# A change to a kernel

A Trainium2 kernel in Tile. Each change is traced through the code before it is run; then its result is given, and at the end why.

## The inputs

From the reference program:

~~~python
kernel_name = 'mk_xattn_ffn_d2_seqx_r8_b64c0d'
~~~

The reference program's inputs, by name, type and shape:

~~~text
x: float32 [16, 128, 256]
fside_S2_0: float32 [128]
ctx_2048: float32 [16, 128, 256]
L0_xattn_k: float32 [16, 256]
L0_ffn_W: float32 [256, 256]
L0_ffn_bias: float32 [256]
L0_ffn_rw1: float32 [64, 256]
L0_ffn_rb1: float32 [64]
L0_ffn_rw2: float32 [32, 64]
L0_ffn_rb2: float32 [32]
L0_ffn_A: float32 [16, 16, 256]
L0_ffn_B: float32 [16, 256, 16]
L0_ffn_gates: float32 [16]
L1_xattn_wq: float32 [256, 256]
L1_xattn_bq: float32 [256]
L1_xattn_wkv: float32 [512, 256]
L1_xattn_bkv: float32 [512]
L1_xattn_wp: float32 [256, 256]
L1_xattn_bp: float32 [256]
L1_ffn_router_w: float32 [32, 256]
L1_ffn_expert_bias: float32 [32]
L1_ffn_gate_w: float32 [32, 128, 256]
L1_ffn_up_w: float32 [32, 128, 256]
L1_ffn_down_w: float32 [32, 256, 128]
L1_ffn_shared_gate_w: float32 [128, 256]
L1_ffn_shared_up_w: float32 [128, 256]
L1_ffn_shared_down_w: float32 [256, 128]
~~~

## The kernel

This version passes the check below. Parts that the changes do not touch are left out, as marked.

~~~python
from contextlib import ExitStack
import concourse.bass as bass
import concourse.tile as tile
from concourse import mybir
from concourse.masks import make_identity
from concourse._compat import with_exitstack
F32 = mybir.dt.float32
U32 = mybir.dt.uint32
I32 = mybir.dt.int32
ET = mybir.EngineType
AF = mybir.ActivationFunctionType
ALU = mybir.AluOpType
AX = mybir.AxisListType
P = 128
B = 16
S = 128
D = 256
NC2 = D // P
NH = 8
NF = S // NH
G = 4
NG = B // G
GT = G * S
E0, R0 = 16, 16
RH = 64
HEADS, DH = 16, 16
E1, TOPK, HID = 32, 4, 128
T = B * S
NDYN = T * TOPK // P - 1
NBLK = E1 + NDYN
RB = T // P
NRB = E1 * RB + 1
ZB = 4
EPS = 1e-5
ROUND = 12582912.0
@with_exitstack
def kernel_body(
    ctx: ExitStack,
# ... lines 39 to 54 left out
    wkvT,
    bk,
    bv,
    wp,
    bp,
    rwT,
    ebias,
    moe_w,
    out,
):
# ... lines 65 to 77 stand in the diff
        if flip[0]:
            V.tensor_copy(dst, src)
        else:
            A.copy(dst, src)
    ident = keep.tile([P, P], F32, name="ident")
    make_identity(nc, ident)
    flipped = keep.tile([P, P], F32, name="flipped")
    GP.memset(flipped, 0.0)
    GP.affine_select(
        out=flipped, in_=flipped, compare_op=ALU.not_equal, fill=1.0,
        base=1 - P, pattern=[[1, P]], channel_multiplier=1,
# ... lines 89 to 111 stand in the diff
        out=tri, in_=tri, compare_op=ALU.is_gt, fill=0.0,
        base=0, pattern=[[1, P]], channel_multiplier=-1,
    )
    ones = keep.tile([P, P], F32, name="ones")
    GP.memset(ones, 1.0)
    upto = keep.tile([E1, 2, E1], F32, name="upto")
    GP.memset(upto, 1.0)
    GP.affine_select(
        out=upto[:, 0, :], in_=upto[:, 0, :], compare_op=ALU.is_ge, fill=0.0,
        base=0, pattern=[[1, E1]], channel_multiplier=-1,
    )
    V.tensor_copy(upto[:, 1, :], ident[:E1, :E1])
    row0 = keep.tile([P, E1], F32, name="row0")
    V.tensor_scalar(row0, iota_f, float(T), None, ALU.mult)
    full = keep.tile([P, RB - 1], F32, name="full")
    V.tensor_scalar(full, iota_f[:, 1:RB], float(P), None, ALU.mult)
    part_u = keep.tile([P, 1], U32, name="part_u")
    GP.iota(part_u, pattern=[[0, 1]], base=0, channel_multiplier=1)
    part_f = keep.tile([P, 1], F32, name="part_f")
    V.tensor_copy(part_f, part_u)
    def layernorm_stats(src, n, pool, name):
        mv = pool.tile([P, n, 2], F32, tag="ln_mv", name=f"mv_{name}")
        for j in range(n):
# ... lines 135 to 161 stand in the diff
        sc = pool.tile([P, n], F32, tag="q_sc", name=f"sc_{name}")
        V.tensor_scalar(sc, am, 1.0 / 127.0, 1e-8, ALU.mult, ALU.max)
        rs = pool.tile([P, n], F32, tag="q_rs", name=f"rsc_{name}")
# ... lines 165 to 173 stand in the diff
    x1 = [keep.tile([P, G, D], F32, name=f"x1_{g}") for g in range(NG)]
    rows_i = [keep.tile([P, G, TOPK], I32, name=f"rows_{g}") for g in range(NG)]
    meta = keep.tile([P, B, TOPK, 2], F32, name="meta")
    hit = keep.tile([P, B, E1], F32, name="hit")
    before = keep.tile([P, B + 1, E1], F32, name="before")
    V.memset(before[:, 0, :], 0.0)
    result_u = keep.tile([P, B, TOPK], U32, name="result_u")
    GP.iota(result_u, pattern=[[P * TOPK, B], [1, TOPK]], base=0, channel_multiplier=TOPK)
    V.tensor_copy(meta[:, :, :, 0], result_u)
    mid_pool = tc.tile_pool(name="mid", bufs=1)
# ... lines 184 to 197 stand in the diff
            A.dma_start(cTf[:, :, cols], ctxT[:, cols].rearrange("(c p) t -> p c t", p=P))
        tt = cp.tile([P, NF, D], F32, name="tt")
        row = kpad.shape[1]
        for f in range(0, NF, 2):
            tr = cp.tile([P, 2, D], F32, tag="tr", name=f"tr_{f}", bufs=3)
            nc.sync.dma_start(tr, bass.AP(kpad.tensor, f * row, [[1, P], [row, 2], [1, D]]))
            pt = ps_c(f"ptt_{f}")
            PE.matmul(pt, flipped, tr.rearrange("p f l -> p (f l)"), start=True, stop=True)
            evacuate(tt[:, f : f + 2, :].rearrange("p f l -> p (f l)"), pt)
        skip_bc = cp.tile([P, S], F32, name="skip_bc")
        A.dma_start(skip_bc, skip.partition_broadcast(P))
        def load(src, shape, name, pool=keep, eng=None):
            t = pool.tile(shape, F32, name=name)
# ... lines 211 to 219 stand in the diff
        rb2_bc = load(rb2.partition_broadcast(P), [P, E0], "rb2_bc")
        gates_bc = load(gates.partition_broadcast(P), [P, E0], "gates_bc")
        at_sb = load(AT.rearrange(chunked, p=P), [P, NC2, E0 * R0], "at_sb")
        wt_sb = load(WT.rearrange(chunked, p=P), [P, NC2, D], "wt_sb")
        bt_sb = load(BT.rearrange(chunked, p=P), [P, NC2, D], "bt_sb")
        bias0_bc = load(bias0.partition_broadcast(P), [P, D], "bias0_bc")
        wq_sb = load(wq.rearrange(chunked, p=P), [P, NC2, D], "wq_sb", cp)
        wp_sb = load(wp.rearrange(chunked, p=P), [P, NC2, D], "wp_sb", cp)
        bq_sb = load(bq, [P, NC2], "bq_sb")
        bp_bc = load(bp.partition_broadcast(P), [P, D], "bp_bc")
        rw_sb = load(rwT.rearrange(chunked, p=P), [P, NC2, E1], "rw_sb")
# ... lines 231 to 239 stand in the diff
            rows = xs_dram[e * T : e * T + ZB * P]
            nc.sync.dma_start(
                rows.rearrange("(m p n) d -> p m (n d)", p=P, n=2),
                zero.unsqueeze(1).to_broadcast([P, ZB // 2, 2 * D]),
            )
        nc.sync.dma_start(xs_dram[E1 * T :], zero[:, :D])
        none = cp.tile([P, NRB // 9, 2], F32, name="none")
        GP.memset(none, 0.0)
        GP.memset(none[:, :, 0:1], float(2 * T * TOPK))
        nc.sync.dma_start(
            meta_dram.rearrange("(m p n) d -> p m (n d)", m=9, p=P),
            none.rearrange("p n d -> p (n d)").unsqueeze(1).to_broadcast([P, 9, NRB // 9 * 2]),
        )
        vT = cp.tile([P, NC2, B, S], F32, name="vT")
        for g in range(NG):
            xn = cp.tile([P, G, D], F32, tag="xn1", name=f"xn1_{g}", bufs=2)
            layernorm(xn, xs[g], G, cp, f"a{g}")
            transpose_pair(vT[:, :, g * G : (g + 1) * G, :], xn, f"v{g}")
        oT = cp.tile([P, NC2, B, S], F32, name="oT")
        cube = [P, HB, NH, NH]
        for hf in range(2):
            bs = slice(hf * HB, (hf + 1) * HB)
            for f in range(NF):
                ch = slice(f * NH, (f + 1) * NH)
                kv = []
                for c in range(NC2):
                    t = cp.tile([P, 512], F32, tag=f"kv{c}", name=f"kv{c}_{hf}_{f}", bufs=3)
                    GP.tensor_tensor(
# ... lines 268 to 287 left out
            for c in range(NC2):
                flat = [P, HB, S]
                t1 = cp.tile(flat, F32, tag="sk1", name=f"sk1_{hf}_{c}", bufs=1)
                GP.tensor_tensor(t1, vT[:, c, bs, :], cT[:, c, bs, :], ALU.mult)
                GP.tensor_tensor(t1, t1, skip_bc.unsqueeze(1).to_broadcast(flat), ALU.mult)
                sk = cp.tile([P, HB * NF], F32, tag="sk", name=f"sk_{hf}_{c}", bufs=2)
                V.tensor_reduce(
                    sk, t1.rearrange("p b (f i) -> p (b f) i", i=NH), AX.X, ALU.add
                )
                t2 = cp.tile([P, HB * NF, NH], F32, tag="sk2", name=f"sk2_{hf}_{c}", bufs=1)
                GP.tensor_tensor(
                    t2,
                    cT[:, c, bs, :].rearrange("p b (f j) -> p (b f) j", j=NH),
                    sk.unsqueeze(2).to_broadcast([P, HB * NF, NH]),
                    ALU.mult,
                )
                ov = oT[:, c, bs, :].rearrange("p b (f j) -> p (b f) j", j=NH)
                GP.tensor_tensor(ov, ov, t2, ALU.add)
            for b0 in range(hf * HB, (hf + 1) * HB, 2):
                po = ps_b(f"po_{b0}")
                pov = po.rearrange("p (j c l) -> p j c l", j=2, c=NC2)
                for j in range(2):
                    for c in range(NC2):
                        PE.transpose(pov[:, j, c, :], oT[:, c, b0 + j, :], ident)
                g, j0 = divmod(b0, G)
                V.tensor_tensor(
                    x1[g][:, j0 : j0 + 2, :],
                    xs[g][:, j0 : j0 + 2, :],
# ... lines 316 to 349 stand in the diff
        wqdT, wpdT = wdT
    sync_dep = mybir.DependencyInfo(mybir.DependencyClass.Sync, mybir.DependencyReason.DATA)
    scatters, metas, results = [], [], []
    def apart(ins, group, done):
        tc.declare_no_dep(ins, group=group, reason="disjoint rows")
        tc.add_to_no_dep_group(group, ins)
        done.append(ins)
# ... lines 357 to 367 stand in the diff
            iota_f[:, :n].unsqueeze(1).to_broadcast([P, G, n]),
# ... lines 369 to 395 stand in the diff
            PE.matmul(plv[:, j, :], hT[:, j * S : (j + 1) * S], rw2_sb, start=True, stop=True)
# ... lines 397 to 403 stand in the diff
        A.activation(e2, df, AF.Exp)
        c1 = gw.tile([P, G], F32, tag="c1", name=f"c1_{g}")
        V.tensor_scalar(c1, e2, 1.0, None, ALU.add)
        V.reciprocal(c1, c1)
        c2 = gw.tile([P, G], F32, tag="c2", name=f"c2_{g}")
        V.tensor_tensor(c2, e2, c1, ALU.mult)
        co = gw.tile(small, F32, tag="co", name=f"co_{g}")
        oh = gw.tile(small, F32, tag="oh0", name=f"oh0_{g}")
        onehot(co, ixf[:, :, 0], E0, "co")
        V.tensor_tensor(co, co, c1.unsqueeze(2).to_broadcast(small), ALU.mult)
# ... lines 414 to 420 stand in the diff
            for j in range(2):
                for c in range(NC2):
                    PE.matmul(
                        pa[:, j * D : (j + 1) * D], xT[:, c, j0 + j, :], at_sb[:, c, :],
                        start=(c == 0), stop=(c == NC2 - 1),
                    )
            wx = gw.tile([P, 2, E0, R0], F32, tag="wx", name=f"wx_{g}_{j0}")
# ... lines 428 to 436 stand in the diff
                    PE.matmul(o, xT[:, c, j0 + j, :], wt_sb[:, c, :], start=(c == 0), stop=False)
                for c in range(NC2):
                    PE.matmul(o, wxT[:, c, j, :], bt_sb[:, c, :], start=False, stop=(c == NC2 - 1))
            V.tensor_tensor(
# ... lines 441 to 529 stand in the diff
            for c in range(NC2):
                PE.matmul(
                    plv[:, j, :], xT4[:, c, j, :], rw_sb[:, c, :],
# ... lines 533 to 540 stand in the diff
        A.activation(e, z, AF.Abs)
        A.activation(e, e, AF.Exp, scale=-1.0)
        u = tmp("u")
# ... lines 544 to 554 stand in the diff
        V.scalar_tensor_tensor(z, z, 0.0, ln, ALU.max, ALU.add)
        sco = tmp("sco")
# ... lines 557 to 565 stand in the diff
        )
        tiles = slice(g * G, (g + 1) * G)
# ... lines 568 to 573 stand in the diff
        PE.matmul(prv, ones, before[:, tiles, :].rearrange("p j e -> p (j e)"), start=False, stop=True)
        row = tmp("row")
        V.tensor_tensor(
# ... lines 577 to 585 stand in the diff
            for k in range(TOPK):
                d = GP.indirect_dma_start(
                    out=xs_dram, in_=xn[:, j, :], in_offset=None,
# ... lines 589 to 598 stand in the diff
        V.tensor_tensor(
            meta[:, tiles, :, 1], share, sm.unsqueeze(2).to_broadcast([P, G, TOPK]), ALU.mult
        )
        for j in range(G):
            for k in range(TOPK):
                d = GP.indirect_dma_start(
                    out=meta_dram, in_=meta[:, g * G + j, k, :], in_offset=None,
# ... lines 606 to 639 stand in the diff
        n = yp.tile([E1, 1], F32, name="n_e", bufs=1)
        V.tensor_copy(n, pn[:E1, 0:1])
        over = yp.tile([E1, RB - 1], F32, name="over", bufs=1)
        V.tensor_scalar(over, full[:E1, :], n, None, ALU.is_lt)
        more = yp.tile([E1, 1], F32, name="more", bufs=1)
        V.tensor_reduce(more, over, AX.X, ALU.add)
        more_bc = yp.tile([E1, P], F32, name="more_bc", bufs=1)
        V.tensor_copy(more_bc, more.to_broadcast([E1, P]))
        pc = ps_c("pc")
        PE.matmul(pc[:, : 2 * E1], more_bc, upto.rearrange("p a e -> p (a e)"), start=True, stop=True)
        cm = yp.tile([P, 2, E1], F32, name="cm", bufs=1)
        V.tensor_copy(cm.rearrange("p a e -> p (a e)"), pc[:, : 2 * E1])
        past = yp.tile([P, E1], F32, name="past", bufs=1)
        V.tensor_scalar(past, cm[:, 0, :], part_f, None, ALU.is_le)
        er = yp.tile([P, 2], F32, name="er", bufs=1)
        V.tensor_reduce(er[:, 0:1], past, AX.X, ALU.add)
        V.tensor_tensor(past, past, cm[:, 1, :], ALU.mult)
        off = yp.tile([P, 1], F32, name="off", bufs=1)
        V.tensor_reduce(off, past, AX.X, ALU.add)
        V.scalar_tensor_tensor(off, off, -1.0, part_f, ALU.mult, ALU.add)
        V.tensor_scalar(off, off, 1.0, None, ALU.add)
        V.scalar_tensor_tensor(er[:, 1:2], er[:, 0:1], float(RB), off, ALU.mult, ALU.add)
        V.tensor_scalar(er[:, 1:2], er[:, 1:2], float(E1 * RB), None, ALU.min)
        V.tensor_scalar(er[:, 0:1], er[:, 0:1], float(E1 - 1), None, ALU.min)
        pe = ps_c("per")
        for i in range(2):
            PE.matmul(pe[0:1, i * P : (i + 1) * P], er[:, i : i + 1], ident, start=True, stop=True)
        table = yp.tile([1, 2, P], I32, name="table", bufs=1)
# ... lines 668 to 671 left out
    def row_table(block_i):
# ... lines 673 to 685 left out
        share = yp.tile([P, NBLK], F32, name="share", bufs=1)
        for i, dst in ((0, result_i), (1, share)):
# ... lines 688 to 698 left out
    def turn(b, xb):
        pt = ps_b(f"xbt_{b}")
# ... lines 701 to 705 left out
    def hidden(b, xbT, w):
        pgu = ps_a(f"pgu_{b}")
# ... lines 708 to 720 left out
        gu = yp.tile([P, 2, P], F32, tag="gu", name=f"gu_{b}", bufs=3)
# ... lines 722 to 728 left out
    def turn_hidden(b, hr):
        pt = ps_b(f"hbt_{b}")
        PE.transpose(pt[:, :P], hr, ident)
        hb = yp.tile([P, P], F32, tag="hbT", name=f"hbT_{b}", bufs=3)
        evacuate(hb, pt[:, :P])
        return hb
    def down(b, hb, w):
        pd = ps_c(f"pdb_{b}")
        PE.matmul(pd[:, :D], hb, w(up0, D), start=True, stop=True)
        yb = yp.tile([P, D], F32, tag="yb", name=f"yb_{b}", bufs=16)
        A.activation(yb, pd[:, :D], AF.Copy, scale=share[:, b : b + 1])
        d = GP.indirect_dma_start(
            out=ys_dram, in_=yb, in_offset=None,
            out_offset=bass.IndirectOffsetOnAxis(ap=result_i[:, b : b + 1], axis=0),
            bounds_check=T * TOPK - 1, oob_is_err=False,
        )
        apart(d.ins, "results", results)
    def combine(g):
        for j in range(g * G, (g + 1) * G):
            yg = yp.tile([P, TOPK * D], F32, tag="yg", name=f"yg_{j}", bufs=6)
            eng = nc.sync if j % 2 else nc.scalar
            ld = eng.dma_start(
                yg, ys_dram[j * P * TOPK : (j + 1) * P * TOPK].rearrange("(p k) d -> p (k d)", p=P)
            )
            after(ld.ins, results)
            E = GP if j % 3 == 2 else V
            E.tensor_tensor(yg[:, : 2 * D], yg[:, : 2 * D], yg[:, 2 * D :], ALU.add)
            E.tensor_tensor(yg[:, :D], yg[:, :D], yg[:, D : 2 * D], ALU.add)
            E.tensor_tensor(acc[g][:, j % G, :], acc[g][:, j % G, :], yg[:, :D], ALU.add)
            if j % 2:
# ... lines 759 to 776 stand in the diff
        return lambda at, n: wts[:, e, at : at + n]
    def further_weights(q):
        e = nc.values_load(
            table[0:1, 0, q : q + 1], engines=[ET.PE], min_val=0, max_val=E1 - 1,
            skip_runtime_bounds_check_because="a count of experts",
        )
        return lambda at, n: wts[:, bass.ds(e, 1), at : at + n].rearrange("p o n -> p (o n)")
    def row_block(q):
        rb = nc.values_load(
# ... lines 786 to 788 left out
        return bass.ds(rb, 1)
    LEAD, TURN, LAG = 8, 2, 3
    xbs, xbTs, hbs, ws = {}, {}, {}, {}
    for i in range(-LEAD, NBLK + LAG):
        b = i + LEAD
        if b < NBLK:
            xbs[b] = load_rows(b, slice(b * RB, b * RB + 1) if b < E1 else row_block(b - E1))
        b = i + TURN
        if 0 <= b < NBLK:
            xbTs[b] = turn(b, xbs.pop(b))
        if 0 <= i < NBLK:
            ws[i] = own_weights(i) if i < E1 else further_weights(i - E1)
            hbs[i] = hidden(i, xbTs.pop(i), ws[i])
        b = i - LAG + 1
        if E1 <= b < NBLK:
            hbs[b] = turn_hidden(b, hbs[b])
        b = i - LAG
        if 0 <= b < NBLK:
# ... lines 807 to 812 stand in the diff
        return np.asarray(i[name])
    k = a("L0_xattn_k")
    kpad = np.zeros((NF, P - 1 + D), k.dtype)
    kpad[:, P - 1 :] = k
    gu = np.stack([a("L1_ffn_gate_w"), a("L1_ffn_up_w")], 1)
    gus = np.stack([a("L1_ffn_shared_gate_w"), a("L1_ffn_shared_up_w")], 0)[None]
    gu = np.concatenate([gu, gus], 0)
    gu = gu.reshape(E1 + 1, 2, HID, NC2, P).transpose(0, 4, 3, 1, 2).reshape(E1 + 1, P, -1)
    dn = np.concatenate([a("L1_ffn_down_w"), a("L1_ffn_shared_down_w")[None]], 0)
    moe_w = np.concatenate([gu, dn.transpose(0, 2, 1)], 2)
# ... lines 823 to 825 left out
    return {
        "x": a("x"),
        "ctxT": a("ctx_2048").transpose(2, 0, 1).reshape(D, B * S),
        "kpad": kpad,
        "skip": a("fside_S2_0").reshape(1, S),
# ... lines 831 to 850 left out
def kernel(**inputs):
# ... lines 852 to 858 left out
    for name, v in _inputs(inputs).items():
        v = _np.ascontiguousarray(v)
        arrays[f"in_{name}_dram"] = v
        args.append(
            nc.dram_tensor(f"in_{name}_dram", v.shape, _mybir.dt.from_np(v.dtype), kind="ExternalInput").ap()
        )
    args.append(nc.dram_tensor("out_0_dram", (B, S, D), F32, kind="ExternalOutput").ap())
# ... lines 866 to 869 left out
~~~

## The check

Each version is built for the chip and then run in the instruction-level simulator with its race detector on. The run must end, and the outputs must be finite and agree with the reference within bounds. A version can fail by a data race, a semaphore race, a deadlock, NaN or inf, wrong values, a read of memory that it has not written, or a refusal by the build. The simulator fills memory that was never written with NaN and refuses most reads of bytes that still belong to an earlier tile. Tile gives a tile its slot at its first write; tiles of one tag take their slots in the order in which the code first writes them, while other ready work may be reordered; a deadlock over slots is found when the kernel is built.

## Change 1, to the kernel above

~~~diff
--- before.py
+++ after.py
@@ -65,13 +65,21 @@
     nc = tc.nc
     V, A, PE, GP = nc.vector, nc.scalar, nc.tensor, nc.gpsimd
     keep = ctx.enter_context(tc.tile_pool(name="keep", bufs=1))
-    ps = ctx.enter_context(tc.tile_pool(name="ps", bufs=2, space=bass.MemoryType.PSUM))
+    psum = {}
+    def open_psum(name, **banks):
+        if psum:
+            psum.pop("pool").__exit__(None, None, None)
+        pool = tc.tile_pool(name=name, bufs=1, space=bass.MemoryType.PSUM, reuse_waits="tile")
+        psum.update(pool=pool, tiles=pool.__enter__(), banks=banks)
+    def bank(tag, name):
+        return psum["tiles"].tile([P, 512], F32, tag=tag, name=name, bufs=psum["banks"][tag])
     def ps_a(name):
-        return ps.tile([P, 512], F32, tag="a", name=name, bufs=4)
+        return bank("a", name)
     def ps_b(name):
-        return ps.tile([P, 512], F32, tag="b", name=name, bufs=2)
+        return bank("b", name)
     def ps_c(name):
-        return ps.tile([P, 512], F32, tag="c", name=name, bufs=2)
+        return bank("c", name)
+    open_psum("ps_conv", a=4, b=2, c=2)
     flip = [0]
     def evacuate(dst, src):
         flip[0] ^= 1
@@ -87,25 +95,12 @@
         out=flipped, in_=flipped, compare_op=ALU.not_equal, fill=1.0,
         base=1 - P, pattern=[[1, P]], channel_multiplier=1,
     )
-    eps_t = keep.tile([P, 1], F32, name="eps_t")
-    GP.memset(eps_t, EPS)
+    minus_round = keep.tile([P, 1], F32, name="minus_round")
+    GP.memset(minus_round, -ROUND)
     iota_u = keep.tile([P, E1], U32, name="iota_u")
     GP.iota(iota_u, pattern=[[1, E1]], base=0, channel_multiplier=0)
     iota_f = keep.tile([P, E1], F32, name="iota_f")
     V.tensor_copy(iota_f, iota_u)
-    par = keep.tile([P, 2], F32, name="par")
-    V.tensor_reduce(
-        par[:, 0:1],
-        ident.rearrange("p (a two d) -> p two a d", two=2, d=DH)[:, 0],
-        AX.XY,
-        ALU.add,
-    )
-    V.tensor_reduce(
-        par[:, 1:2],
-        ident.rearrange("p (a two d) -> p two a d", two=2, d=DH)[:, 1],
-        AX.XY,
-        ALU.add,
-    )
     tri = keep.tile([P, P], F32, name="tri")
     GP.memset(tri, 1.0)
     GP.affine_select(
@@ -135,27 +130,29 @@
             st = pool.tile([P, 6], F32, tag="ln_st", name=f"st_{name}_{j}", bufs=4)
             V.bn_stats(st, src[:, j, :])
             V.bn_aggr(mv[:, j, :], st)
-        sd = pool.tile([P, n], F32, tag="ln_sd", name=f"sd_{name}")
-        A.activation(sd, mv[:, :, 1], AF.Sqrt, bias=eps_t)
         rs = pool.tile([P, n], F32, tag="ln_rs", name=f"rs_{name}")
-        V.reciprocal(rs, sd)
-        return mv, rs
+        V.tensor_scalar(rs, mv[:, :, 1], EPS, -0.5, ALU.add, ALU.pow)
+        nb = pool.tile([P, n], F32, tag="ln_nb", name=f"nb_{name}")
+        V.scalar_tensor_tensor(nb, mv[:, :, 0], -1.0, rs, ALU.mult, ALU.mult)
+        return rs, nb
+    def normalize(dst, src, n, rs, nb):
+        for j in range(n):
+            A.activation(
+                dst[:, j, :], src[:, j, :], AF.Identity, bias=nb[:, j : j + 1], scale=rs[:, j : j + 1]
+            )
     def layernorm(dst, src, n, pool, name):
-        mv, rs = layernorm_stats(src, n, pool, name)
-        for j in range(n):
-            V.tensor_scalar(
-                dst[:, j, :], src[:, j, :], mv[:, j, 0:1], rs[:, j : j + 1],
-                ALU.subtract, ALU.mult,
-            )
+        rs, nb = layernorm_stats(src, n, pool, name)
+        normalize(dst, src, n, rs, nb)
+    def transpose_two(dst, src, j0, name, copy=None):
+        pt = ps_b(f"pt_{name}_{j0}")
+        ptv = pt.rearrange("p (j c s) -> p j c s", j=2, c=NC2)
+        for j in range(2):
+            for c in range(NC2):
+                PE.transpose(ptv[:, j, c, :], src[:, j0 + j, c * P : (c + 1) * P], ident)
+        (copy or evacuate)(dst[:, :, j0 : j0 + 2, :].rearrange("p c j s -> p j c s"), ptv)
     def transpose_pair(dst, src, name):
-        n = src.shape[1]
-        for j0 in range(0, n, 2):
-            pt = ps_b(f"pt_{name}_{j0}")
-            ptv = pt.rearrange("p (j c s) -> p j c s", j=2, c=NC2)
-            for j in range(2):
-                for c in range(NC2):
-                    PE.transpose(ptv[:, j, c, :], src[:, j0 + j, c * P : (c + 1) * P], ident)
-            evacuate(dst[:, :, j0 : j0 + 2, :].rearrange("p c j s -> p j c s"), ptv)
+        for j0 in range(0, src.shape[1], 2):
+            transpose_two(dst, src, j0, name)
     def quantize(dst, src, n, pool, name):
         am = pool.tile([P, n], F32, tag="q_am", name=f"am_{name}")
         V.tensor_reduce(am, src, AX.X, ALU.max, apply_absolute_value=True)
@@ -165,9 +162,12 @@
         V.reciprocal(rs, sc)
         for j in range(n):
             V.tensor_scalar(dst[:, j, :], src[:, j, :], rs[:, j : j + 1], ROUND, ALU.mult, ALU.add)
-        V.tensor_scalar(dst, dst, ROUND + 127.0, ROUND - 127.0, ALU.min, ALU.max)
+        return sc
+    def unquantize(dst, n, sc):
         for j in range(n):
-            V.tensor_scalar(dst[:, j, :], dst[:, j, :], ROUND, sc[:, j : j + 1], ALU.subtract, ALU.mult)
+            V.tensor_scalar(
+                dst[:, j, :], dst[:, j, :], ROUND, sc[:, j : j + 1], ALU.subtract, ALU.mult
+            )
     xs_dram = tc.dram_tile([NRB * P, D], F32, name="xs_dram")
     meta_dram = tc.dram_tile([NRB * P, 2], F32, name="meta_dram")
     ys_dram = tc.dram_tile([T * TOPK, D], F32, name="ys_dram")
@@ -184,14 +184,16 @@
     mid = mid_pool.__enter__()
     kT = mid.tile([P, NC2, B * S], F32, name="kT")
     va = mid.tile([P, B, HEADS, DH + 1], F32, name="va")
+    cT = mid.tile([P, NC2, B, S], F32, name="cT")
+    cTf = cT.rearrange("p c b s -> p c (b s)")
+    wkv_sb = mid.tile([P, NC2, 2 * D], F32, name="wkv_sb")
+    bv_bc = mid.tile([P, D], F32, name="bv_bc")
     with tc.tile_pool(name="conv", bufs=1) as cp:
         xs = []
         for g in range(NG):
             t = cp.tile([P, G, D], F32, name=f"xs_{g}")
             nc.sync.dma_start(t, x[g * G : (g + 1) * G].rearrange("b s d -> s b d"))
             xs.append(t)
-        cT = cp.tile([P, NC2, B, S], F32, name="cT")
-        cTf = cT.rearrange("p c b s -> p c (b s)")
         HB = B // 2
         for hf in range(2):
             cols = slice(hf * HB * S, (hf + 1) * HB * S)
@@ -211,9 +213,9 @@
             (eng or nc.sync).dma_start(t, src)
             return t
         chunked = "(c p) o -> p c o"
-        wkv_sb = load(wkvT.rearrange(chunked, p=P), [P, NC2, 2 * D], "wkv_sb", cp)
+        nc.sync.dma_start(wkv_sb, wkvT.rearrange(chunked, p=P))
         bk_sb = load(bk, [P, NC2], "bk_sb")
-        bv_bc = load(bv.partition_broadcast(P), [P, D], "bv_bc", cp)
+        nc.sync.dma_start(bv_bc, bv.partition_broadcast(P))
         rw1_sb = load(rw1T.rearrange(chunked, p=P), [P, NC2, RH], "rw1_sb")
         rb1_sb = load(rb1, [RH, 1], "rb1_sb")
         rw2_sb = load(rw2T, [RH, E0], "rw2_sb")
@@ -231,9 +233,7 @@
         eb_bc = load(ebias.partition_broadcast(P), [P, E1], "eb_bc")
         rbg = keep.tile([P, E0], F32, name="rbg")
         GP.tensor_tensor(rbg, rb2_bc, gates_bc, ALU.add)
-        bqm = keep.tile([P, 2, NC2], F32, name="bqm")
-        for par_i in range(2):
-            V.tensor_scalar(bqm[:, par_i, :], bq_sb, par[:, par_i : par_i + 1], None, ALU.mult)
+        V.tensor_scalar(bk_sb, bk_sb, 0.25, None, ALU.mult)
         zero = cp.tile([P, 2 * D], F32, name="zero")
         GP.memset(zero, 0.0)
         for e in range(E1):
@@ -316,34 +316,10 @@
                     po.rearrange("p (j d) -> p j d", j=2),
                     ALU.add,
                 )
-        GP.memset(va, 1.0)
-        for t4 in range(NG):
-            cols = slice(t4 * GT, (t4 + 1) * GT)
-            for o in range(NC2):
-                pk = ps_c(f"pk_{t4}_{o}")
-                for c in range(NC2):
-                    PE.matmul(
-                        pk, wkv_sb[:, c, o * P : (o + 1) * P], cTf[:, c, cols],
-                        start=(c == 0), stop=(c == NC2 - 1),
-                    )
-                A.activation(kT[:, o, cols], pk, AF.Identity, bias=bk_sb[:, o : o + 1])
-            for b in range(t4 * G, (t4 + 1) * G):
-                pv = ps_c(f"pv_{b}")
-                for c in range(NC2):
-                    PE.matmul(
-                        pv[:, :D], cT[:, c, b, :], wkv_sb[:, c, D : 2 * D],
-                        start=(c == 0), stop=(c == NC2 - 1),
-                    )
-                V.tensor_tensor(
-                    va[:, b, :, 0:DH],
-                    pv[:, :D].rearrange("p (h d) -> p h d", d=DH),
-                    bv_bc.rearrange("p (h d) -> p h d", d=DH),
-                    ALU.add,
-                )
         wdT = []
         for nm, w in (("wq", wq_sb), ("wp", wp_sb)):
             wd = cp.tile([P, NC2, D], F32, tag="wd", name=f"{nm}_d", bufs=2)
-            quantize(wd, w, NC2, cp, nm)
+            unquantize(wd, NC2, quantize(wd, w, NC2, cp, nm))
             t = keep.tile([P, NC2, NC2, P], F32, name=f"{nm}_dT")
             transpose_pair(t, wd, nm)
             wdT.append(t.rearrange("p c o s -> p c (o s)"))
@@ -357,11 +333,15 @@
     def after(ins, done):
         for d in done:
             tc.add_manual_dep(ins, d.name, sync_dep, reason="rows of all")
-    at_pool = tc.tile_pool(name="at", bufs=2)
+    at_pool = tc.tile_pool(name="at", bufs=2, reuse_waits="tile")
     gw = at_pool.__enter__()
-    wsh = gw.tile([P, moe_w.shape[2]], F32, name="wsh", bufs=1)
+    rt_pool = tc.tile_pool(name="rt", bufs=2, side="right", reuse_waits="tile")
+    rt = rt_pool.__enter__()
+    GP.memset(va, 1.0)
+    wsh = rt.tile([P, moe_w.shape[2]], F32, name="wsh", bufs=1)
     nc.sync.dma_start(wsh, moe_w[E1])
     acc = x1
+    open_psum("ps_groups", s=3, b=2, v=1, c=2)
     def onehot(dst, idx, n, name):
         V.tensor_tensor(
             dst,
@@ -369,27 +349,58 @@
             idx.unsqueeze(2).to_broadcast([P, G, n]),
             ALU.is_equal,
         )
-    def top8(src, name):
-        mx = gw.tile([P, G, 8], F32, tag="mx", name=f"mx_{name}")
-        ix = gw.tile([P, G, 8], U32, tag="ix", name=f"ix_{name}")
+    def top8(src, name, pool):
+        mx = pool.tile([P, G, 8], F32, tag="mx", name=f"mx_{name}")
+        ix = pool.tile([P, G, 8], U32, tag="ix", name=f"ix_{name}")
         for j in range(G):
             V.max(mx[:, j, :], src[:, j, :])
             V.max_index(ix[:, j, :], mx[:, j, :], src[:, j, :])
-        ixf = gw.tile([P, G, 8], F32, tag="ixf", name=f"ixf_{name}")
+        ixf = pool.tile([P, G, 8], F32, tag="ixf", name=f"ixf_{name}")
         V.tensor_copy(ixf, ix)
         return mx, ixf
-    def lora_ffn(g):
+    def keys_values(t4):
+        cols = slice(t4 * GT, (t4 + 1) * GT)
+        for o in range(NC2):
+            pk = ps_c(f"pk_{t4}_{o}")
+            for c in range(NC2):
+                PE.matmul(
+                    pk, wkv_sb[:, c, o * P : (o + 1) * P], cTf[:, c, cols],
+                    start=(c == 0), stop=(c == NC2 - 1),
+                )
+            A.activation(kT[:, o, cols], pk, AF.Identity, bias=bk_sb[:, o : o + 1], scale=0.25)
+            yield
+        for b in range(t4 * G, (t4 + 1) * G):
+            pv = ps_c(f"pv_{b}")
+            for c in range(NC2):
+                PE.matmul(
+                    pv[:, :D], cT[:, c, b, :], wkv_sb[:, c, D : 2 * D],
+                    start=(c == 0), stop=(c == NC2 - 1),
+                )
+            V.tensor_tensor(
+                va[:, b, :, 0:DH],
+                pv[:, :D].rearrange("p (h d) -> p h d", d=DH),
+                bv_bc.rearrange("p (h d) -> p h d", d=DH),
+                ALU.add,
+            )
+            yield
+    def prepare(g):
         xn = gw.tile([P, G, D], F32, tag="xn", name=f"xn2_{g}")
-        layernorm(xn, x1[g], G, gw, f"b{g}")
+        rs, nb = layernorm_stats(x1[g], G, gw, f"b{g}")
+        yield
+        normalize(xn, x1[g], G, rs, nb)
         GP.tensor_tensor(x1[g], x1[g], bias0_bc.unsqueeze(1).to_broadcast([P, G, D]), ALU.add)
+        yield
         xT = gw.tile([P, NC2, G, S], F32, tag="xT", name=f"xT2_{g}")
-        transpose_pair(xT, xn, f"f{g}")
+        for j0 in range(0, G, 2):
+            transpose_two(xT, xn, j0, f"f{g}", A.copy)
+            yield
         xTf = xT.rearrange("p c j s -> p c (j s)")
         ph = ps_c(f"ph_{g}")
         for c in range(NC2):
             PE.matmul(ph[:RH, :], rw1_sb[:, c, :], xTf[:, c, :], start=(c == 0), stop=(c == NC2 - 1))
         hT = gw.tile([RH, GT], F32, tag="hT", name=f"hT_{g}", bufs=1)
         A.activation(hT, ph[:RH, :], AF.Silu, bias=rb1_sb)
+        yield
         pl = ps_c(f"pl_{g}")
         plv = pl[:, : G * E0].rearrange("p (j e) -> p j e", j=G)
         for j in range(G):
@@ -397,7 +408,9 @@
         small = [P, G, E0]
         lg = gw.tile(small, F32, tag="lg0", name=f"lg0_{g}")
         V.tensor_tensor(lg, plv, rbg.unsqueeze(1).to_broadcast(small), ALU.add)
-        mx, ixf = top8(lg, f"r{g}")
+        yield
+        mx, ixf = top8(lg, f"r{g}", gw)
+        yield
         df = gw.tile([P, G], F32, tag="df", name=f"df_{g}")
         V.tensor_tensor(df, mx[:, :, 1], mx[:, :, 0], ALU.subtract)
         e2 = gw.tile([P, G], F32, tag="e2", name=f"e2_{g}")
@@ -414,7 +427,9 @@
         onehot(oh, ixf[:, :, 1], E0, "oh")
         V.tensor_tensor(oh, oh, c2.unsqueeze(2).to_broadcast(small), ALU.mult)
         V.tensor_tensor(co, co, oh, ALU.add)
+        yield
         x2 = gw.tile([P, G, D], F32, tag="x2", name=f"x2_{g}")
+        wxs = {}
         for j0 in range(0, G, 2):
             pa = ps_c(f"pa_{g}_{j0}")
             pav = pa.rearrange("p (j e r) -> p j e r", j=2, e=E0)
@@ -428,9 +443,12 @@
             V.tensor_tensor(
                 wx, pav, co[:, j0 : j0 + 2, :].unsqueeze(3).to_broadcast([P, 2, E0, R0]), ALU.mult
             )
+            wxs[j0] = wx
+            yield
+        for j0 in range(0, G, 2):
             wxT = gw.tile([P, NC2, 2, S], F32, tag="wxT", name=f"wxT_{g}_{j0}")
-            transpose_pair(wxT, wx.rearrange("p j e r -> p j (e r)"), f"w{g}_{j0}")
-            pf = ps_a(f"pf_{g}_{j0}")
+            transpose_two(wxT, wxs[j0].rearrange("p j e r -> p j (e r)"), 0, f"w{g}_{j0}", A.copy)
+            pf = ps_c(f"pf_{g}_{j0}")
             for j in range(2):
                 o = pf[:, j * D : (j + 1) * D]
                 for c in range(NC2):
@@ -441,89 +459,129 @@
                 x2[:, j0 : j0 + 2, :], x1[g][:, j0 : j0 + 2, :],
                 pf.rearrange("p (j d) -> p j d", j=2), ALU.add,
             )
-        return x2
-    def attention(g, x2):
+            yield
         xn = gw.tile([P, G, D], F32, tag="xn", name=f"xn3_{g}")
         layernorm(xn, x2, G, gw, f"c{g}")
         GP.tensor_tensor(x2, x2, bp_bc.unsqueeze(1).to_broadcast([P, G, D]), ALU.add)
-        xd = gw.tile([P, G, D], F32, tag="xd", name=f"xd_{g}", bufs=1)
-        quantize(xd, xn, G, gw, f"x{g}")
+        yield
+        sc = quantize(xn, xn, G, gw, f"x{g}")
+        yield
+        unquantize(xn, G, sc)
         xT = gw.tile([P, NC2, G, S], F32, tag="xT", name=f"xT3_{g}")
-        transpose_pair(xT, xd, f"q{g}")
-        xTf = xT.rearrange("p c j s -> p c (j s)")
-        qm = gw.tile([P, 2, NC2, GT], F32, tag="qm", name=f"qm_{g}", bufs=1)
+        for j0 in range(0, G, 2):
+            transpose_two(xT, xn, j0, f"q{g}", A.copy)
+        yield
+        qT = gw.tile([P, NC2, GT], F32, tag="qT", name=f"qT_{g}")
         for o in range(NC2):
             pq = ps_c(f"pq_{g}_{o}")
             for c in range(NC2):
                 PE.matmul(
-                    pq, wqdT[:, c, o * P : (o + 1) * P], xTf[:, c, :],
+                    pq, wqdT[:, c, o * P : (o + 1) * P], xT[:, c].rearrange("p j s -> p (j s)"),
                     start=(c == 0), stop=(c == NC2 - 1),
                 )
-            for i in range(2):
+            A.activation(qT[:, o, :], pq, AF.Identity, bias=bq_sb[:, o : o + 1])
+        ready[g] = qT, x2
+        yield
+    ready = {}
+    NKB = 2
+    kblk = [gw.tile([P, NC2, NH, S], F32, name=f"kblk_{i}", bufs=1) for i in range(NKB)]
+    for t in kblk:
+        GP.memset(t, 0.0)
+    def spread_keys(b):
+        for h in range(NH):
+            rows = slice(h * DH, (h + 1) * DH)
+            nc.sync.dma_start(kblk[b % NKB][rows, :, h, :], kT[rows, :, b * S : (b + 1) * S])
+    def attention():
+        n_steps = 4 * B
+        exs, pts, eTs, pvs, ods, scs = {}, {}, {}, {}, {}, {}
+        for b in range(NKB):
+            spread_keys(b)
+        for n in range(n_steps + 7):
+            if n < n_steps:
+                b, r = divmod(n, 4)
+                g, j = divmod(b, G)
+                qT = ready[g][0]
+                sc = bank("s", f"s_{n}")
+                PE.matmul(
+                    sc, qT[:, r // 2, j * S : (j + 1) * S],
+                    kblk[b % NKB][:, r // 2, (r % 2) * 4 : (r % 2) * 4 + 4, :].rearrange("p h m -> p (h m)"),
+                    start=True, stop=True,
+                )
+                if r == 3 and b + NKB < B:
+                    spread_keys(b + NKB)
+                scv = sc.rearrange("p (a m) -> p a m", a=4)
+                nm = gw.tile([P, 4], F32, tag="nm", name=f"nm_{n}", bufs=4)
+                V.tensor_reduce(nm, scv, AX.X, ALU.max, negate=True)
+                ex = gw.tile([P, 4, S], F32, tag="ex", name=f"ex_{n}", bufs=4)
+                for a in range(4):
+                    A.activation(ex[:, a, :], scv[:, a, :], AF.Exp, bias=nm[:, a : a + 1])
+                exs[n] = ex
+            m = n - 2
+            if 0 <= m < n_steps:
+                ex = exs.pop(m)
+                pt = ps_b(f"pe_{m}")
+                for a in range(4):
+                    PE.transpose(pt[:, a * S : (a + 1) * S], ex[:, a, :], ident)
+                eT = gw.tile([P, 4, S], F32, tag="eT", name=f"eT_{m}", bufs=3)
+                A.copy(eT.rearrange("p a n -> p (a n)"), pt)
+                eTs[m] = eT
+            m = n - 3
+            if 0 <= m < n_steps:
+                b, r = divmod(m, 4)
+                if r == 0:
+                    pvs[b] = bank("v", f"pav_{b}")
+                eT = eTs.pop(m)
+                pov = pvs[b][:, : HEADS * (DH + 1)].rearrange("p (h d) -> p h d", d=DH + 1)
+                for a in range(4):
+                    h = r * 4 + a
+                    PE.matmul(pov[:, h, :], eT[:, a, :], va[:, b, h, :], start=True, stop=True)
+                if r == 3:
+                    rd = gw.tile([P, HEADS], F32, tag="rd", name=f"rd_{b}")
+                    V.reciprocal(rd, pov[:, :, DH])
+                    ob = gw.tile([P, 1, D], F32, tag="ob", name=f"ob_{b}")
+                    V.tensor_tensor(
+                        ob.rearrange("p one (h d) -> p (one h) d", d=DH), pov[:, :, 0:DH],
+                        rd.unsqueeze(2).to_broadcast([P, HEADS, DH]), ALU.mult,
+                    )
+                    ods[b] = gw.tile([P, 1, D], F32, tag="od", name=f"od_{b}")
+                    scs[b] = quantize(ods[b], ob, 1, gw, f"o{b}")
+                    pvs.pop(b)
+            m = n - 5
+            if 0 <= m < n_steps and m % 4 == 3:
+                b = m // 4
+                od = ods.pop(b)
+                pt = ps_b(f"pot_{b}")
+                for c in range(NC2):
+                    PE.transpose(pt[:, c * P : (c + 1) * P], od[:, 0, c * P : (c + 1) * P], ident)
+                oTb = gw.tile([P, NC2, S], F32, tag="oTb", name=f"oTb_{b}")
                 A.activation(
-                    qm[:, i, o, :], pq, AF.Identity,
-                    bias=bqm[:, i, o : o + 1], scale=par[:, i : i + 1],
-                )
-        for j in range(G):
-            b = g * G + j
-            tok = slice(j * S, (j + 1) * S)
-            mem = slice(b * S, (b + 1) * S)
-            sc = [ps_a(f"s_{b}_{r}") for r in range(4)]
-            for o in range(NC2):
-                for i in range(2):
-                    at = o * 2 + i
-                    for r in range(4):
-                        rows = slice(32 * r, 32 * r + 32)
-                        PE.matmul(
-                            sc[r][:, at * S : (at + 1) * S],
-                            qm[rows, i, o, tok], kT[rows, o, mem],
-                            start=True, stop=True,
-                        )
-            nm = gw.tile([P, 4, 4], F32, tag="nm", name=f"nm_{b}")
-            po = ps_c(f"pav_{b}")
-            pov = po[:, : HEADS * (DH + 1)].rearrange("p (h d) -> p h d", d=DH + 1)
-            for r in range(4):
-                scv = sc[r].rearrange("p (a m) -> p a m", a=4)
-                V.tensor_reduce(nm[:, r, :], scv, AX.X, ALU.max, negate=True)
-                V.tensor_scalar(nm[:, r, :], nm[:, r, :], 0.25, None, ALU.mult)
-                ex = gw.tile([P, 4, S], F32, tag="ex", name=f"ex_{b}_{r}", bufs=4)
-                for at in range(4):
-                    A.activation(
-                        ex[:, at, :], scv[:, at, :], AF.Exp, bias=nm[:, r, at : at + 1], scale=0.25
+                    oTb.rearrange("p c n -> p (c n)"), pt[:, :D], AF.Identity, bias=minus_round
+                )
+                ods[b] = oTb
+            m = n - 6
+            if 0 <= m < n_steps and m % 4 == 3:
+                b = m // 4
+                g, j = divmod(b, G)
+                oTb = ods.pop(b)
+                pp = ps_c(f"pp_{b}")
+                for c in range(NC2):
+                    PE.matmul(
+                        pp[:, :D], oTb[:, c, :], wpdT[:, c, :], start=(c == 0), stop=(c == NC2 - 1)
                     )
-                pt = ps_b(f"pe_{b}_{r}")
-                for at in range(4):
-                    PE.transpose(pt[:, at * S : (at + 1) * S], ex[:, at, :], ident)
-                eT = gw.tile([P, 4, S], F32, tag="eT", name=f"eT_{b}_{r}", bufs=3)
-                evacuate(eT.rearrange("p a n -> p (a n)"), pt)
-                for at in range(4):
-                    h = (at // 2) * 8 + 2 * r + at % 2
-                    PE.matmul(pov[:, h, :], eT[:, at, :], va[:, b, h, :], start=True, stop=True)
-            rd = gw.tile([P, HEADS], F32, tag="rd", name=f"rd_{b}")
-            V.reciprocal(rd, pov[:, :, DH])
-            ob = gw.tile([P, 1, D], F32, tag="ob", name=f"ob_{b}")
-            V.tensor_tensor(
-                ob.rearrange("p one (h d) -> p (one h) d", d=DH), pov[:, :, 0:DH],
-                rd.unsqueeze(2).to_broadcast([P, HEADS, DH]), ALU.mult,
-            )
-            od = gw.tile([P, 1, D], F32, tag="od", name=f"od_{b}")
-            quantize(od, ob, 1, gw, f"o{b}")
-            pt = ps_b(f"pot_{b}")
-            for c in range(NC2):
-                PE.transpose(pt[:, c * P : (c + 1) * P], od[:, 0, c * P : (c + 1) * P], ident)
-            oTb = gw.tile([P, NC2, S], F32, tag="oTb", name=f"oTb_{b}")
-            evacuate(oTb.rearrange("p c n -> p (c n)"), pt[:, :D])
-            pp = ps_c(f"pp_{b}")
-            for c in range(NC2):
-                PE.matmul(
-                    pp[:, :D], oTb[:, c, :], wpdT[:, c, :], start=(c == 0), stop=(c == NC2 - 1)
-                )
-            V.tensor_tensor(acc[g][:, j, :], x2[:, j, :], pp[:, :D], ALU.add)
-    def moe_router(g):
-        xn = gw.tile([P, G, D], F32, tag="xn", name=f"xn4_{g}")
-        layernorm(xn, acc[g], G, gw, f"d{g}")
-        xT4 = gw.tile([P, NC2, G, S], F32, tag="xT", name=f"xT4_{g}")
-        transpose_pair(xT4, xn, f"m{g}")
+                V.scalar_tensor_tensor(
+                    acc[g][:, j, :], pp[:, :D], scs.pop(b), ready[g][1][:, j, :], ALU.mult, ALU.add
+                )
+            yield
+    xT4s = {}
+    def route(g):
+        xn = rt.tile([P, G, D], F32, tag="xn4", name=f"xn4_{g}")
+        rs, nb = layernorm_stats(acc[g], G, rt, f"d{g}")
+        normalize(xn, acc[g], G, rs, nb)
+        yield
+        xT4 = xT4s[g] = rt.tile([P, NC2, G, S], F32, tag="xT4", name=f"xT4_{g}")
+        for j0 in range(0, G, 2):
+            transpose_two(xT4, xn, j0, f"m{g}", A.copy)
+            yield
         pl = ps_c(f"pr_{g}")
         plv = pl[:, : G * E1].rearrange("p (j e) -> p j e", j=G)
         for j in range(G):
@@ -533,8 +591,8 @@
                     start=(c == 0), stop=(c == NC2 - 1),
                 )
         shape = [P, G, E1]
-        def tmp(name, bufs=1):
-            return gw.tile(shape, F32, tag=name, name=f"{name}_{g}", bufs=bufs)
+        def tmp(name):
+            return rt.tile(shape, F32, tag=name, name=f"{name}_{g}", bufs=1)
         z = tmp("z")
         V.tensor_copy(z, plv)
         e = tmp("e")
@@ -544,22 +602,26 @@
         V.tensor_scalar(u, e, 1.0, None, ALU.add)
         ln = tmp("ln")
         A.activation(ln, u, AF.Ln)
+        yield
         V.tensor_scalar(u, u, 1.0, None, ALU.subtract)
         one = tmp("one")
         V.tensor_scalar(one, u, 0.0, None, ALU.is_equal)
         V.tensor_tensor(u, u, one, ALU.add)
         V.reciprocal(u, u)
+        yield
         V.tensor_tensor(ln, ln, u, ALU.mult)
         V.tensor_tensor(ln, ln, one, ALU.add)
         V.tensor_tensor(ln, ln, e, ALU.mult)
         V.scalar_tensor_tensor(z, z, 0.0, ln, ALU.max, ALU.add)
         sco = tmp("sco")
-        A.activation(sco, z, AF.Sqrt)
+        V.tensor_scalar(sco, z, 0.5, None, ALU.pow)
         bsc = tmp("bsc")
         V.tensor_tensor(bsc, sco, eb_bc.unsqueeze(1).to_broadcast(shape), ALU.add)
-        _, ixf = top8(bsc, f"m{g}")
+        yield
+        _, ixf = top8(bsc, f"m{g}", rt)
+        yield
         four = [P, G, TOPK, E1]
-        oh = gw.tile(four, F32, tag="oh4", name=f"oh4_{g}", bufs=1)
+        oh = rt.tile(four, F32, tag="oh4", name=f"oh4_{g}", bufs=1)
         V.tensor_tensor(
             oh, iota_f.unsqueeze(1).unsqueeze(1).to_broadcast(four),
             ixf[:, :, :TOPK].unsqueeze(3).to_broadcast(four), ALU.is_equal,
@@ -568,6 +630,7 @@
         V.tensor_reduce(hit[:, tiles, :], oh.rearrange("p j k e -> p j e k"), AX.X, ALU.add)
         for j in range(g * G, (g + 1) * G):
             V.tensor_tensor(before[:, j + 1, :], before[:, j, :], hit[:, j, :], ALU.add)
+        yield
         pr = ps_c(f"prank_{g}")
         prv = pr[:, : G * E1]
         PE.matmul(prv, tri, hit[:, tiles, :].rearrange("p j e -> p (j e)"), start=True, stop=False)
@@ -577,9 +640,9 @@
             row, prv.rearrange("p (j e) -> p j e", j=G),
             row0.unsqueeze(1).to_broadcast(shape), ALU.add,
         )
-        pick = gw.tile(four, F32, tag="pick", name=f"pick_{g}", bufs=1)
+        pick = rt.tile(four, F32, tag="pick", name=f"pick_{g}", bufs=1)
         V.tensor_tensor(pick, oh, row.unsqueeze(2).to_broadcast(four), ALU.mult)
-        rows_f = gw.tile([P, G, TOPK], F32, tag="rows_f", name=f"rows_f_{g}")
+        rows_f = rt.tile([P, G, TOPK], F32, tag="rows_f", name=f"rows_f_{g}")
         V.tensor_reduce(rows_f, pick, AX.X, ALU.add)
         V.tensor_copy(rows_i[g], rows_f)
         for j in range(G):
@@ -589,10 +652,11 @@
                     out_offset=bass.IndirectOffsetOnAxis(ap=rows_i[g][:, j, k : k + 1], axis=0),
                 )
                 apart(d.ins, "scatter", scatters)
+        yield
         V.tensor_tensor(pick, oh, sco.unsqueeze(2).to_broadcast(four), ALU.mult)
-        share = gw.tile([P, G, TOPK], F32, tag="share", name=f"share_{g}")
+        share = rt.tile([P, G, TOPK], F32, tag="share", name=f"share_{g}")
         V.tensor_reduce(share, pick, AX.X, ALU.add)
-        sm = gw.tile([P, G], F32, tag="sm", name=f"sm_{g}")
+        sm = rt.tile([P, G], F32, tag="sm", name=f"sm_{g}")
         V.tensor_reduce(sm, share, AX.X, ALU.add)
         V.tensor_scalar(sm, sm, 1e-20, None, ALU.add)
         V.reciprocal(sm, sm)
@@ -606,34 +670,38 @@
                     out_offset=bass.IndirectOffsetOnAxis(ap=rows_i[g][:, j, k : k + 1], axis=0),
                 )
                 apart(d.ins, "meta", metas)
-        return xT4
+        yield
     up0 = NC2 * 2 * HID
-    def shared_expert(g, xT4):
+    def shared_expert(g):
+        xT4 = xT4s.pop(g)
         wgu = wsh[:, :up0].rearrange("p (c w i) -> p c w i", c=NC2, w=2)
         xTf = xT4.rearrange("p c j s -> p c (j s)")
-        pg, pu = ps_a(f"pg_{g}"), ps_a(f"pu_{g}")
-        for w, pgu in ((0, pg), (1, pu)):
+        gu = []
+        for w in range(2):
+            pgu = ps_c(f"pg{w}_{g}")
             for c in range(NC2):
                 PE.matmul(pgu, wgu[:, c, w, :], xTf[:, c, :], start=(c == 0), stop=(c == NC2 - 1))
-        gc = gw.tile([P, GT], F32, tag="gc", name=f"gc_{g}", bufs=1)
-        V.tensor_scalar(gc, pg, 7.0, -7.0, ALU.min, ALU.max)
-        uc = gw.tile([P, GT], F32, tag="uc", name=f"uc_{g}", bufs=1)
-        V.tensor_scalar(uc, pu, 7.0, -7.0, ALU.min, ALU.max)
+            t = rt.tile([P, GT], F32, tag=f"gu{w}", name=f"gus{w}_{g}", bufs=1)
+            V.tensor_scalar(t, pgu, 7.0, -7.0, ALU.min, ALU.max)
+            gu.append(t)
+            yield
+        gc, uc = gu
         A.activation(gc, gc, AF.Silu)
-        hh = gw.tile([P, GT], F32, tag="hh", name=f"hh_{g}", bufs=1)
-        GP.tensor_tensor(hh, gc, uc, ALU.mult)
+        V.tensor_tensor(uc, gc, uc, ALU.mult)
+        yield
         for j0 in range(0, G, 2):
-            pd = ps_b(f"pd_{g}_{j0}")
+            pd = ps_c(f"pd_{g}_{j0}")
             for j in range(2):
                 PE.matmul(
                     pd[:, j * D : (j + 1) * D],
-                    hh[:, (j0 + j) * S : (j0 + j + 1) * S], wsh[:, up0 : up0 + D],
+                    uc[:, (j0 + j) * S : (j0 + j + 1) * S], wsh[:, up0 : up0 + D],
                     start=True, stop=True,
                 )
             V.tensor_tensor(
                 acc[g][:, j0 : j0 + 2, :], acc[g][:, j0 : j0 + 2, :],
                 pd.rearrange("p (j d) -> p j d", j=2), ALU.add,
             )
+            yield
     def block_table():
         pn = ps_c("pn")
         PE.matmul(pn[:E1, 0:1], before[:, B, :], ones[:, 0:1], start=True, stop=True)
@@ -759,18 +827,38 @@
                 nc.sync.dma_start(
                     out[j - 1 : j + 1].rearrange("b s d -> s b d"), acc[g][:, j % G - 1 : j % G + 1, :]
                 )
-    x2s = {0: lora_ffn(0)}
+    def chain(*stages):
+        for stage in stages:
+            yield from stage
+    def turns(*stages):
+        stages = list(stages)
+        while stages:
+            stages = [st for st in stages if next(st, stages) is not stages]
+    turns(chain(*[keys_values(t4) for t4 in range(NG)]), prepare(0))
+    attend = attention()
+    behind = iter(())
     for g in range(NG):
-        if g + 1 < NG:
-            x2s[g + 1] = lora_ffn(g + 1)
-        attention(g, x2s.pop(g))
-        shared_expert(g, moe_router(g))
+        ahead = prepare(g + 1) if g + 1 < NG else iter(())
+        for r in range(16):
+            next(attend)
+            if g and r == 7:
+                behind = chain(behind, route(g - 1), *([shared_expert(g - 1)] if g - 1 < 2 else []))
+            next(ahead, None)
+            next(behind, None)
+            next(behind, None)
+        turns(ahead)
+    turns(attend, behind)
     at_pool.__exit__(None, None, None)
     mid_pool.__exit__(None, None, None)
-    yp = ctx.enter_context(tc.tile_pool(name="yp", bufs=1))
-    wts = yp.tile([P, E1, moe_w.shape[2]], F32, name="wts")
+    wt_pool = ctx.enter_context(tc.tile_pool(name="wt", bufs=1, reuse_waits="tile"))
+    wts = wt_pool.tile([P, E1, moe_w.shape[2]], F32, name="wts")
     for e in range(E1):
-        A.dma_start(wts[:, e, :], moe_w[e])
+        nc.sync.dma_start(wts[:, e, :], moe_w[e])
+    turns(route(NG - 1))
+    turns(shared_expert(NG - 2), shared_expert(NG - 1))
+    rt_pool.__exit__(None, None, None)
+    open_psum("ps_blocks", a=4, b=2, c=2)
+    yp = ctx.enter_context(tc.tile_pool(name="yp", bufs=1, reuse_waits="tile"))
     table, block_i = block_table()
     result_i, share = row_table(block_i)
     def own_weights(e):
@@ -807,6 +895,7 @@
             down(b, hbs.pop(b), ws.pop(b))
     for g in range(NG):
         combine(g)
+    psum.pop("pool").__exit__(None, None, None)
 def _inputs(i):
     import numpy as np
     def a(name):
~~~

### Trace

1. Hunks in order.
- PSUM: one pool becomes `open_psum` with three successive pools (`ps_conv` 4+2+2, `ps_groups` s3 b2 v1 c2, `ps_blocks` 4+2+2).
- `eps_t`, `par` and `bqm` go; `minus_round` is added; `bk_sb` is scaled by 0.25.
- Layernorm: rstd by `ALU.pow`, normalising on ScalarE with `nb`, `rs`.
- `transpose_two` is split out; `quantize` loses the clamp, `unquantize` is new.
- `cT`, `wkv_sb`, `bv_bc` move to `mid`; K/V become the generator `keys_values`.
- New pool `rt` (right side) holds `wsh` and the router tiles.
- `prepare` merges the LoRA FFN and the q projection (tags xn, xT, x2, wx, qT).
- `attention` becomes a skewed pipeline with block-diagonal `kblk`, filled by SBUF to SBUF DMA.
- `route` and `shared_expert` become generators; the driver interleaves them; `wts` gets its own pool.

2. PSUM banks: 8, 3+2+1+2 = 8, 8. `ps_a` was removed from the group phase (`pf`, `pg` now `ps_c`); `hidden` uses `ps_a` after `open_psum("ps_blocks")`. No missing tag. A bank is written and read within one yield segment for tags c, b and s. Tag v spans steps: `pav_b` is read at m = 4b+3 (n = 4b+6), and `pav_{b+1}` is first written at n = 4b+7. One slot suffices.

3. Driver count. Each g calls `next(attend)` 16 times, so n runs 16g..16g+15. `prepare` yields: 1, 2, two transposes (4), hT 5, lg 6, top8 7, co 8, wx 10, pf 12, 13, quantize 14, transposes 15, `ready[g]` 16. `ready[g+1]` is set at r = 15, before n = 16(g+1) reads it.

4. Does `route(g-1)` read `acc` before its last row is written? Last b = 4g−1 has m = 16g−1, written at n = m+6 = 16g+5, that is r = 5. The route is chained at r == 7. For g = 3 the tail n = 64..70 runs in `turns(attend, behind)` before `route(NG - 1)`. Closed. Shared experts 0, 1 follow their routes in the chain; 2 and 3 run at the end, needing `xT4_2` and `xT4_3` together: tag xT4 has 2 slots, and `xT4_1` is released by `shared_expert(1)`, earlier in the chain than `route(2)`.

5. Slot cycles in `gw` (bufs 2). x2: `x2_{g+1}` is first written at the 11th `next(ahead)`, r = 10 of g; `x2_{g-1}` is last read at r = 5. Two live. qT: `qT_{g+1}` written at r = 15, `qT_{g-1}` long dead. `q_sc` shared by `x{g}` and `o{b}`: `sc_o{b}` is written at n = 4b+6 and read at n = 4b+9 (r = 2→5, 6→9, 10→13, 14→17). `sc_x` is written at r = 13 after attend, read at r = 14 after attend, where `sc_o` of r = 14 is written. Two live at most. od: written 4b+6, read 4b+8. ex: lives 2 steps, bufs 4. eT: 1 step. xn: `xn2` dead by r = 3, `xn3` at r = 12. No cycle.

6. `kblk`. Zeroed by `GP.memset(t, 0.0)`; `spread_keys` writes rows 16h..16h+15 of block h for both chunks from `kT[rows, :, b*S:(b+1)*S]`, partitions from dim 0 on both sides. `spread_keys(b + NKB)` is traced after the r == 3 matmul of b, so Tile records the write-after-read. All `kT` is traced in the first `turns`, before `attention` starts. Step r uses chunk r//2, heads (r%2)*4+a, so global head 8(r//2)+4(r%2)+a = 4r+a, matching `h = r * 4 + a` on `va`. The zero rows mask other heads, replacing `par`.

7. Scale. k' = 0.25·pk + 0.25·bk, as `bk_sb` is pre-scaled once; Exp now has scale 1 with bias −max. Same softmax. `GP.memset(va, 1.0)` precedes `keys_values`, leaving column DH at one. The four `pov` matmuls use start=True on disjoint columns with no accumulation; the Trainium skill, "PSUM — Partial Sum Buffer", says such a flag clears bits and not data.

8. Quantisation. |src·rs| ≤ 127 up to rounding error, which the ROUND addition rounds to 127, so the clamp is redundant. For `od`, ROUND+q (integer near 1.26e7, below 2^24) passes an fp32 transpose, then `bias=minus_round` removes it; the per-token `scs[b]` is applied to `pp`, whose partitions are tokens. PE sees exact values if the transpose moves fp32 uncast, which the same page states. In-place `quantize(xn, xn)` is fully aligned.

9. `ALU.pow` on VectorE: the Trainium skill does not say whether it is legal; `var+EPS > 0` and `z ≥ 0`, so values are finite. A refusal is possible, not shown.

10. SBUF, conv phase. `cT`, `wkv_sb`, `bv_bc` only change pools while both are open; no growth.

11. SBUF, group phase, KiB per partition. keep: ident, flipped, tri, ones 2; x1 16; meta, hit, before, result about 5; at, wt, bt 6; bias0, bp 2; rw1, rw and small about 2; wq/wp dT 4; about 37. mid: kT 16, va 17, cT 16, wkv 4, bv 1 = 54. gw: xn 8, xT 8, x2 8, qT 8, kblk 2×8 = 16, hT 2, wx 4, wxT 4, ex 8, eT 6, ob, od, oTb 6, small about 3 = 81. rt: wsh (512+256)·4 = 3, xn4 8, xT4 8, seven tmps 0.5 each plus row 4, oh4 2, pick 2, gu 4, small 1 = 32. Total about 204. The Trainium skill, "SBUF — State Buffer", gives about 208 usable, so bytes are needed.

12. Bytes. keep: 2048 + upto 256, iota 256, row0 128, full 64, x1 16384, rows 256, meta 512, hit 2048, before 2176, result_u 256, rw1 512, rw2 64, rb2/gates/rbg 192, 6144, 2048, rw 256, eb 128, dT 4096, about seven 32-byte tiles 224 = 38048. mid 16384+17408+16384+4096+1024 = 55296. gw large 78 KiB = 79872; small: ln 64+128+64+64 = 320, q 192, mx/ix/ixf 768, lg/co/oh 1536, df/e2/c1/c2 256, nm 128, rd 128 = 3328; 83200. rt: 3072+16384+ tmps z,e,u,ln,one,sco,bsc,row 4096 +4096+4096 = 31744; small 320+768+128+128+64 = 1408; 33152. Sum 209696 against about 212800: fits by about 3 KiB with 32-byte padding.

13. Late phase. keep 38048 + wts 32·3072 = 98304 + rt 33152 = 169504. Fits. `rt` closes after `wt` opens, on the other side; `yp` then matches the earlier footprint. The `wts` loads reuse bytes of `at` and `mid`; `reuse_waits="tile"` governs those waits.

14. Removed waits. Scatters into `xs_dram` read `xn4` in `rt`; `yp` reuses those bytes only after the pool exit and its releases. The zero fill and `after` lines are untouched; lines 673–705 are left out.

15. Weighing. Indices, slot orders and values close. The riskiest new access is the `spread_keys` overwrite of `kblk`, closed by its place after the matmul under `if r == 3 and b + NKB < B`. Remaining risks are a build refusal from the thin SBUF margin or `ALU.pow`, and races under `reuse_waits`. None follows from the printed lines; the forecast is a pass.

Verdict before the run: it passes the check (chance of passing: 62 in 100).

### Result

The version deadlocked.

~~~text
DeadlockException: Deadlock detected!
Tile gus1_3_4490 (needed by I-4491, InstTensorScalarPtr from kernel.py::685) is waiting for a slot of tag 'gu1' of pool 'rt' (bufs=1); all of that tag's slots are held by gus1_2_4485.
If the tiles on a line above must be live at the same time, raise bufs= for their tag or give some of them another tag.
  line 955, in kernel: with _tile.TileContext(nc) as tc:
~~~

## Trying a fix

The message says `gus1_3` waits for the only slot of tag `gu1` in `rt`, held by `gus1_2`. `turns(shared_expert(NG - 2), shared_expert(NG - 1))` alternates experts 2 and 3. `uc`, which is `gus1_2`, is last read by the matmuls into `pd_2_0` and `pd_2_2`. Tag `c` is first written in the order `pd_2_0`, `pd_3_0`, `pd_2_2`, `pd_3_2`. `pd_3_0` reads `gus1_3`, which waits for `gus1_2`, whose release waits for `pd_2_2`, which stands behind `pd_3_0`: a cycle. The new `turns` line set it off. A repair must finish expert 2 before expert 3 writes its pair. Doubling both tags adds 4096 bytes to the 209696 counted, past about 212800, so the order is mended. The earlier pair, experts 0 and 1, is already chained.

~~~diff
--- before.py
+++ after.py
@@ -856,5 +856,5 @@
         nc.sync.dma_start(wts[:, e, :], moe_w[e])
     turns(route(NG - 1))
-    turns(shared_expert(NG - 2), shared_expert(NG - 1))
+    turns(chain(shared_expert(NG - 2), shared_expert(NG - 1)))
     rt_pool.__exit__(None, None, None)
     open_psum("ps_blocks", a=4, b=2, c=2)
~~~

`chain` puts both `pd_2` matmul groups before the first write of `gus0_3` and `gus1_3`, so every release that expert 3 needs stands earlier in the code. `xT4_2` and `xT4_3` still fit the two slots of `xT4`, and no bytes are added. The deadlock may have hidden something else: `ALU.pow`, or a race over bytes reused under `reuse_waits`. Those risks remain, but a pass is more likely. Chance of passing: 80 in 100.

The patched version was refused by the build.

~~~text
DOES NOT COMPILE: (TensorScalarPtr: I-270)Source Kernel "kernel:"File "kernel.py",line 134 [INTERNAL_ERROR] [NCC_IXCG864] ISA check failed
 6# 0x000055E10181359B in bin/walrus_driver
[cut]
~~~

### A second try, on top of the first

The first fault is gone: the build no longer reports a deadlock over slots, and a fault that it hid now shows. The refusal names a `TensorScalarPtr`, I-270, at `kernel.py` line 134, with NCC_IXCG864, "ISA check failed"; the rest of the listing is cut. Counted from the hunk header `+130`, line 134 is `V.tensor_scalar(rs, mv[:, :, 1], EPS, -0.5, ALU.add, ALU.pow)` in `layernorm_stats`, which the change put in place of a `Sqrt` activation and a reciprocal. Its `ALU.pow` is the likely ground, since other two-operation `tensor_scalar` lines, such as the one for `sc`, are in the version that passes. `sco` uses `ALU.pow` too. A repair can form both roots without it. Adding EPS on VectorE keeps `eps_t` out, and `rs`, `nb` and the ScalarE normalising stay.

~~~diff
--- before.py
+++ after.py
@@ -132,5 +132,7 @@
             V.bn_aggr(mv[:, j, :], st)
         rs = pool.tile([P, n], F32, tag="ln_rs", name=f"rs_{name}")
-        V.tensor_scalar(rs, mv[:, :, 1], EPS, -0.5, ALU.add, ALU.pow)
+        V.tensor_scalar(rs, mv[:, :, 1], EPS, None, ALU.add)
+        A.activation(rs, rs, AF.Sqrt)
+        V.reciprocal(rs, rs)
         nb = pool.tile([P, n], F32, tag="ln_nb", name=f"nb_{name}")
         V.scalar_tensor_tensor(nb, mv[:, :, 0], -1.0, rs, ALU.mult, ALU.mult)
@@ -615,5 +617,5 @@
         V.scalar_tensor_tensor(z, z, 0.0, ln, ALU.max, ALU.add)
         sco = tmp("sco")
-        V.tensor_scalar(sco, z, 0.5, None, ALU.pow)
+        A.activation(sco, z, AF.Sqrt)
         bsc = tmp("bsc")
         V.tensor_tensor(bsc, sco, eb_bc.unsqueeze(1).to_broadcast(shape), ALU.add)
~~~

Both roots use forms that the passing version has: an `AF.Sqrt` activation and a VectorE reciprocal, so no printed line keeps `ALU.pow`. No tile is added, and the generators yield where they did, so slots and bytes stay as counted. Values match the old layernorm up to rounding. Still unproven are the simulator's races under `reuse_waits`, the routing choices near ties, and any further refusal behind this one. A pass is likely, not certain. Chance of passing: 80 in 100.

The patched version passed the check.

The run confirms that the build accepts the order and both roots, and that the check passes; no chip ran it. The slot cycle is cured, at the price of the interleaving of the last two shared experts and of both `ALU.pow` forms. No run tested the `sco` line alone. The first try's "must finish expert 2" is too strong: by step 12's count a second `gu1` slot alone adds 2048 bytes, 211744 in all, under about 212800, and it would let `gus1_3` be written while `gus1_2` is live. No run tried it.

## Why change 1 failed

The check states the rule for the deadlock: tiles of one tag are first written in code order, so a tile whose input waits for a slot blocks every later tile of its own tag. Before the change, each group's shared expert ran to its end before the next began.

The second fault is one of legality: an instruction has to pass the ISA check whatever its values. The old kernel formed both roots with `AF.Sqrt`. That `ALU.pow` is the refused part is likely, since the message names no operation.

On a chip. The build stops while the instructions are being ordered, so no program exists and nothing reaches a chip.

The trace in hindsight. Step 4 reached the line and checked one tag: "2 and 3 run at the end, needing `xT4_2` and `xT4_3` together: tag xT4 has 2 slots". Step 5 ran slot cycles for `gw` only, so no step set the `bufs=1` tags of `rt` against two live instances, although step 11 counted "gu 4", one 2 KiB slot each.

Running `turns` by hand for five rounds would have shown `gus1_3` written in round 2 while `gus1_2` is read until round 5.

Step 2's "written and read within one yield segment for tags c" holds but does not rule out a cycle through tag `c`: the matmul that first writes `pd_3_0` waits for `gus1_3`. Step 15's "slot orders and values close" is false for slot orders. Its list of remaining risks also leaves out a deadlock, which did follow from the printed lines. The byte sums of step 12 add up; of its "about seven 32-byte tiles" the printed lines show six.

Step 9 named `ALU.pow` as a possible refusal, and the second run refused the instruction at the first of its two lines. Its argument that the values are finite bears on the simulator, not on the build. The patched version keeps neither line.

To carry over. When a driver interleaves two instances of the same generator, list every tag whose tile lives across a `yield` and compare `bufs` with the number of live instances. Where `bufs` is short, write out the first-write order of the other tags they share and test whether the holder's last reader stands behind a tile that needs the waiting one. Treat an operation that no passing line uses as a separate risk of refusal, which a deadlock found earlier can hide.
